# A change to a kernel

A Trainium2 kernel in Tile for eight cores. Each change is traced through the code before it is run; then its result is given, and at the end why.

## The inputs

From the reference program:

~~~python
kernel_name = 'mk_adj_resnorm_d2_adj_1024_38a92d'
def setup_float32(seed: int = 0):
    np.random.seed(seed)
    _w = jnp.asarray
    def _rec_inputs():
        import jax
        import jax.numpy as jnp
        _gk = jax.random.key(0)
        x = -0.0003929 + 0.9999 * jax.random.normal(jax.random.fold_in(_gk, 1), (32, 512, 1024), jnp.float32)
        _w = (1.0 + jnp.arange(512, dtype=jnp.float32)) ** -0.5
        _w = _w / _w.mean()
        _pij = jnp.clip(0.0625 * _w[:, None] * _w[None, :], 0.0, 1.0)
        _a = jax.random.uniform(jax.random.fold_in(_gk, 2), (512, 512)) < _pij
        _a = jnp.logical_or(_a, jnp.swapaxes(_a, -1, -2))
        _a = jnp.logical_or(_a, jnp.eye(512, dtype=bool))
        _af = _a.astype(jnp.float32)
        _af = _af * jax.random.uniform(jax.random.fold_in(_gk, 3), (512, 512), jnp.float32, 0.05, 0.198159)
        adj = _af
        return x, adj
    x, adj = _rec_inputs()
    def _L0_gnn_setup():
        import jax, jax.numpy as jnp
        import numpy as np
        NEG_SLOPE = 0.01
        key = jax.random.key(0)
        k1, k2, k3, k4, k5 = jax.random.split(key, 5)
        B, C, N, O = (32, 512, 1024, 512)
        x = jax.random.normal(k1, (B, C, N), dtype=jnp.float32)
        wq = jax.random.normal(k2, (C,), dtype=jnp.float32) * (1.0 / np.sqrt(C))
        wk = jax.random.normal(k3, (C,), dtype=jnp.float32) * (1.0 / np.sqrt(C))
        wm = jax.random.normal(k4, (O, C), dtype=jnp.float32) * (1.0 / np.sqrt(C))
        bm = jax.random.normal(k5, (O,), dtype=jnp.float32) * 0.01
        return {'x': x, 'wq': wq, 'wk': wk, 'wm': wm, 'bm': bm}
    _L0_gnn_all = _L0_gnn_setup()
    _L0_gnn_in = {k: v for k, v in _L0_gnn_all.items() if k in ('wq', 'wk', 'bm', )}
    del _L0_gnn_all
    def _L1_gnn_setup():
        import jax, jax.numpy as jnp
        import numpy as np
        DIM = 199
        K_HOP = 3
        def _khop_support(n, k):
            A = np.eye(n, dtype=np.float64)
            idx = np.arange(n)
            A[idx, (idx + 1) % n] = 1.0
            A[(idx + 1) % n, idx] = 1.0
            S = np.linalg.matrix_power(A, k)
            return (S > 0).astype(np.float32)
        key = jax.random.key(0)
        kx, kk = jax.random.split(key)
        batch, n, f = (256, DIM, 1024)
        x = jax.random.normal(kx, (batch, n, f), dtype=jnp.float32)
        support = jnp.asarray(_khop_support(n, K_HOP))
        limit = float(np.sqrt(6.0 / (n + n)))
        kernel = jax.random.uniform(kk, (n, n), minval=-limit, maxval=limit, dtype=jnp.float32)
        bias = jnp.zeros((f,), dtype=jnp.float32)
        return {'x': x, 'support': support, 'kernel': kernel, 'bias': bias}
    _L1_gnn_all = _L1_gnn_setup()
    _L1_gnn_in = {k: v for k, v in _L1_gnn_all.items() if k in ('bias', )}
    del _L1_gnn_all
    return {
        "x": x,
        "adj": adj,
        "L0_gnn_wq": _L0_gnn_in["wq"],
        "L0_gnn_wk": _L0_gnn_in["wk"],
        "L0_gnn_bm": _L0_gnn_in["bm"],
        "L1_gnn_bias": _L1_gnn_in["bias"],
    }
def setup_inputs():
    return {k: jnp.asarray(v).astype(jnp.bfloat16) for k, v in setup_float32(0).items()}
~~~

## The kernel

This version passes the check below.

~~~python
import concourse.bass as bass
import concourse.tile as tile
from concourse import mybir
from concourse.libnrt import (
    PhysicalAddress,
    get_dma_mask_from_physical,
    logical_to_physical_core_id,
)
from concourse.masks import make_identity
BF = mybir.dt.bfloat16
F32 = mybir.dt.float32
ALU = mybir.AluOpType
ACTF = mybir.ActivationFunctionType
AX = mybir.AxisListType
ET = mybir.EngineType
P = 128
NB = 4
C = 512
N = 1024
CT = C // P
NT = N // P
EPS = 1e-5
SLOPE = 0.01
def input_shard_spec():
    return {"x": (("core_a", "core_b", "hbm"), None, None)}
def kernel(tc, ins, outs):
    nc = tc.nc
    x, adj = ins["x"], ins["adj"]
    wq, wk, bm, bias = ins["L0_gnn_wq"], ins["L0_gnn_wk"], ins["L0_gnn_bm"], ins["L1_gnn_bias"]
    out = outs[0]
    recv = nc.dram_tensor("recv_stage", [NB * CT, 7, P, N], BF, kind="Internal")
    with (
        tc.tile_pool(name="const", bufs=1) as const,
        tc.tile_pool(name="xp", bufs=1) as xp,
        tc.tile_pool(name="wk", bufs=2) as wp,
        tc.tile_pool(name="one", bufs=1) as op,
        tc.tile_pool(name="small", bufs=4) as sp,
        tc.tile_pool(name="psb", bufs=3, space=bass.MemoryType.PSUM) as psb,
        tc.tile_pool(name="psy", bufs=2, space=bass.MemoryType.PSUM) as psy,
        tc.collective(replica_groups=[list(range(8))], shared_outs=[recv[:]], sems=NB * CT) as cc,
    ):
        xs = [xp.tile([P, CT, N], BF, name=f"x{b}") for b in range(NB)]
        adj_sb = const.tile([P, CT, C], BF, name="adj_sb")
        rows = const.tile([12, P], BF, name="rows")
        bias_bf = const.tile([P, N], BF, name="bias_bf")
        nc.sync.dma_start(out=adj_sb[:], in_=adj[:, :].rearrange("(t p) m -> p t m", p=P))
        nc.scalar.dma_start(out=rows[0:4, :], in_=wq[:].rearrange("(t p) -> t p", p=P))
        nc.scalar.dma_start(out=rows[4:8, :], in_=wk[:].rearrange("(t p) -> t p", p=P))
        nc.scalar.dma_start(out=rows[8:12, :], in_=bm[:].rearrange("(t p) -> t p", p=P))
        for b in range(NB):
            nc.sync.dma_start(out=xs[b][:], in_=x[b].rearrange("(t p) n -> p t n", p=P))
        nc.scalar.dma_start(out=bias_bf[:], in_=bias[:].partition_broadcast(P))
        epst = const.tile([P, 1], F32, name="epst")
        nc.vector.memset(epst[:], EPS)
        ident = const.tile([P, P], BF, name="ident")
        make_identity(nc, ident[:])
        wmT = const.tile([P, CT, C], BF, name="wmT")
        for t in range(CT):
            pt = psy.tile([P, C], BF, name="pt", tag="y")
            for o in range(CT):
                nc.tensor.transpose(pt[:, o * P:(o + 1) * P], adj_sb[:, o, t * P:(t + 1) * P], ident[:])
            nc.vector.tensor_copy(wmT[:, t, :], pt[:])
        vt = psy.tile([P, 12], BF, name="vt", tag="y")
        nc.tensor.transpose(vt[:], rows[:], ident[0:12, 0:12])
        wqk = const.tile([P, CT, 2], BF, name="wqk")
        nc.vector.tensor_copy(wqk[:].rearrange("p t j -> p j t"), vt[:, 0:8].rearrange("p (j t) -> p j t", j=2))
        nbm = const.tile([P, CT], F32, name="nbm")
        nc.vector.tensor_scalar(nbm[:], vt[:, 8:12], -1.0, None, ALU.mult)
        w2 = const.tile([P, CT, C], BF, name="w2")
        for t in range(CT):
            nc.vector.tensor_tensor(w2[:, t, :], adj_sb[:, t, :], adj_sb[:, t, :], ALU.mult)
            blk = w2[:, t, t * P:(t + 1) * P]
            nc.vector.tensor_tensor(blk, blk, ident[:], ALU.add)
        ys, wts, dinv, x1s, zst = {}, {}, {}, {}, {}
        def y_stage(b, nts):
            if b not in ys:
                ys[b] = (
                    wp.tile([P, NT, C], BF, name="y"),
                    psy.tile([P, NT, 2], F32, name="qk", tag="qk", bufs=1) if False else None,
                )
            yt = ys[b][0]
            for j in nts:
                py = psy.tile([P, C], F32, name="py", tag="y")
                for t in range(CT):
                    nc.tensor.matmul(py[:], lhsT=xs[b][:, t, j * P:(j + 1) * P], rhs=wmT[:, t, :],
                                     start=(t == 0), stop=(t == CT - 1))
                nc.scalar.activation(yt[:, j, :], py[:], ACTF.Copy, scale=bcol[b][:, j:j + 1])
        bcol, acol, abrow = {}, {}, {}
        def qk_stage(b):
            pq = psy.tile([P, NT, 2], F32, name="pq", tag="y")
            for j in range(NT):
                for t in range(CT):
                    nc.tensor.matmul(pq[:, j, :], lhsT=xs[b][:, t, j * P:(j + 1) * P], rhs=wqk[:, t, :],
                                     start=(t == 0), stop=(t == CT - 1))
            qk = sp.tile([P, NT, 2], F32, name="qk")
            nc.vector.tensor_copy(qk[:], pq[:])
            q, k = qk[:, :, 0], qk[:, :, 1]
            qm = sp.tile([P, 1], BF, name="qm")
            nc.vector.reduce_max(qm[:], q, AX.X)
            pm = psy.tile([P, P], F32, name="pm", tag="y")
            nc.tensor.matmul(pm[:], lhsT=qm[:, 0:1].to_broadcast([P, P]), rhs=ident[:], start=True, stop=True)
            qmax = sp.tile([P, 1], F32, name="qmax")
            nc.vector.reduce_max(qmax[:], pm[:], AX.X)
            s = sp.tile([P, NT], F32, name="s")
            nc.vector.tensor_scalar(s[:], q, qmax[:, 0:1], None, ALU.subtract)
            tp = sp.tile([P, 2, NT], F32, name="tp")
            nc.vector.tensor_scalar(tp[:, 0, :], k, qmax[:, 0:1], 0.0, ALU.add, ALU.min)
            nc.vector.tensor_scalar(tp[:, 1, :], k, qmax[:, 0:1], 0.0, ALU.add, ALU.max)
            ac = sp.tile([P, NT], F32, name="ac")
            bc = sp.tile([P, NT], F32, name="bc")
            nc.scalar.activation(ac[:], s[:], ACTF.Exp, scale=1.0 - SLOPE)
            nc.scalar.activation(bc[:], s[:], ACTF.Exp, scale=SLOPE)
            ab = sp.tile([P, 2, NT], BF, name="ab")
            nc.scalar.activation(ab[:, 0, :], tp[:, 0, :], ACTF.Exp, scale=1.0 - SLOPE)
            nc.scalar.activation(ab[:, 1, :], tp[:, 1, :], ACTF.Exp, scale=-(1.0 - SLOPE))
            bcb = sp.tile([P, NT], BF, name="bcb")
            nc.vector.tensor_copy(bcb[:], bc[:])
            AB = wp.tile([P, 2, N], BF, name="AB")
            for h in range(2):
                pb = psb.tile([P, N], F32, name="pb", tag="big")
                for j in range(NT):
                    nc.tensor.matmul(pb[:, j * P:(j + 1) * P], lhsT=ab[:, h, j:j + 1].to_broadcast([P, P]),
                                     rhs=ident[:], start=True, stop=True)
                nc.scalar.copy(AB[:, h, :], pb[:])
            bcol[b], acol[b], abrow[b] = bc, ac, (AB, bcb)
        def w_stage(b):
            AB, _ = abrow[b]
            wt = op.tile([P, NT, N], BF, name="wt")
            for j in range(NT):
                nc.vector.scalar_tensor_tensor(wt[:, j, :], AB[:, 0, :], acol[b][:, j:j + 1], AB[:, 1, :],
                                               ALU.mult, ALU.max)
            wts[b] = wt
        def d_stage(b):
            _, bcb = abrow[b]
            pd = psb.tile([P, N], F32, name="pd", tag="big")
            for h in range(2):
                for j in range(NT):
                    nc.tensor.matmul(pd[:, h * 512:(h + 1) * 512], lhsT=bcb[:, j:j + 1].to_broadcast([P, P]),
                                     rhs=wts[b][:, j, h * 512:(h + 1) * 512], start=(j == 0), stop=(j == NT - 1))
            di = wp.tile([P, N], F32, name="di")
            nc.vector.reciprocal(di[:], pd[:])
            dinv[b] = di
        def ln_tail(src, sm, dst, on_act):
            nm = sp.tile([P, 1], F32, name="nm")
            nc.vector.tensor_scalar(nm[:], sm[:], -1.0 / N, None, ALU.mult)
            junk = wp.tile([P, N], BF, name="junk")
            sq = sp.tile([P, 1], F32, name="sq")
            nc.scalar.activation(junk[:], src, ACTF.Square, bias=nm[:, 0:1], accum_out=sq[:])
            rs = sp.tile([P, 1], F32, name="rs")
            nc.scalar.activation(rs[:], sq[:], ACTF.Ln, scale=1.0 / N, bias=epst[:, 0:1])
            nc.scalar.activation(rs[:], rs[:], ACTF.Exp, scale=-0.5)
            if on_act:
                nb = sp.tile([P, 1], F32, name="nb")
                nc.vector.tensor_tensor(nb[:], nm[:], rs[:], ALU.mult)
                nc.scalar.activation(dst, src, ACTF.Identity, bias=nb[:, 0:1], scale=rs[:, 0:1])
            else:
                nc.vector.tensor_scalar(dst, src, nm[:, 0:1], rs[:, 0:1], ALU.add, ALU.mult)
        def agg_stage(b, t):
            pa = psb.tile([P, N], F32, name="pa", tag="big")
            for h in range(2):
                for j in range(NT):
                    nc.tensor.matmul(pa[:, h * 512:(h + 1) * 512], lhsT=ys[b][0][:, j, t * P:(t + 1) * P],
                                     rhs=wts[b][:, j, h * 512:(h + 1) * 512], start=(j == 0), stop=(j == NT - 1))
            z = wp.tile([P, N], F32, name="z")
            nc.vector.tensor_tensor(z[:], pa[:], dinv[b][:], ALU.mult)
            zs = sp.tile([P, 1], F32, name="zs")
            nc.vector.scalar_tensor_tensor(z[:], z[:], nbm[:, t:t + 1], xs[b][:, t, :], ALU.max, ALU.add,
                                           accum_out=zs[:])
            if b not in x1s:
                x1s[b] = wp.tile([P, CT, N], BF, name="x1")
            ln_tail(z[:], zs, x1s[b][:, t, :], True)
        def out_stage(b, t):
            po = psb.tile([P, N], F32, name="po", tag="big")
            for h in range(2):
                for j in range(CT):
                    nc.tensor.matmul(po[:, h * 512:(h + 1) * 512], lhsT=w2[:, j, t * P:(t + 1) * P],
                                     rhs=x1s[b][:, j, h * 512:(h + 1) * 512], start=(j == 0), stop=(j == CT - 1))
            u = wp.tile([P, N], F32, name="u")
            us = sp.tile([P, 1], F32, name="us")
            nc.vector.scalar_tensor_tensor(u[:], po[:], 1.0, bias_bf[:], ALU.mult, ALU.add, accum_out=us[:])
            ln_tail(u[:], us, xs[b][:, t, :], False)
        qk_stage(0)
        y_stage(0, range(NT))
        w_stage(0)
        qk_stage(1)
        y_stage(1, range(NT))
        for b in range(NB):
            d_stage(b)
            if b + 2 < NB:
                qk_stage(b + 2)
            for t in range(CT):
                agg_stage(b, t)
                if b >= 1:
                    out_stage(b - 1, t)
                if b + 2 < NB:
                    y_stage(b + 2, range(2 * t, 2 * t + 2))
            if b + 1 < NB:
                w_stage(b + 1)
        for t in range(CT):
            out_stage(NB - 1, t)
        for arm in tc.SwitchCoreId([ET.Pool, ET.SP], n=256):
            rank = arm.logical % 8
            base = arm.logical - rank
            if rank:
                dst = PhysicalAddress.from_phys(logical_to_physical_core_id(base, arm.node_id_4), node_id=arm.node_id_4)
                mask = get_dma_mask_from_physical(arm.pa.phys, dst.phys)
                for b in range(NB):
                    for t in range(CT):
                        k = b * CT + t
                        cc.remote_dma(recv[k, rank - 1], xs[b][:, t, :], remote_sem=cc.sems[k],
                                      pid=dst.pnc, routing_id=dst.rid, dma_engine_mask=mask)
            else:
                total = 0
                for r in range(1, 8):
                    src = logical_to_physical_core_id(base + r, arm.node_id_4)
                    total += get_dma_mask_from_physical(src, arm.pa.phys).bit_count()
                cc.wait_entry_barrier(synchronizes=[recv[:]])
                ov = out.rearrange("(r b) c n -> b r c n", b=NB)
                for b in range(NB):
                    for t in range(CT):
                        k = b * CT + t
                        nc.sync.dma_start(out=ov[b, 0, t * P:(t + 1) * P, :], in_=xs[b][:, t, :])
                        cc.wait_inc(cc.sems[k], total, acquire=[recv[k]])
                        nc.sync.dma_start(out=ov[b, 1:8, t * P:(t + 1) * P, :], in_=recv[k])
~~~

## The check

Each version is built for the chip and then run in the instruction-level simulator with its race detector on. The run must end, and the outputs must be finite and agree with the reference within bounds. A version can fail by a data race, a semaphore race, a deadlock, NaN or inf, wrong values, a read of memory that it has not written, or a refusal by the build. The simulator fills memory that was never written with NaN and refuses most reads of bytes that still belong to an earlier tile. Tile gives a tile its slot at its first write; tiles of one tag take their slots in the order in which the code first writes them, while other ready work may be reordered; a deadlock over slots is found when the kernel is built.

## Change 1, to the kernel above

~~~diff
--- before.py
+++ after.py
@@ -1,3 +1,4 @@
+import contextlib
 import concourse.bass as bass
 import concourse.tile as tile
 from concourse import mybir
@@ -19,6 +20,7 @@
 N = 1024
 CT = C // P
 NT = N // P
+S = 3
 EPS = 1e-5
 SLOPE = 0.01
 def input_shard_spec():
@@ -28,7 +30,6 @@
     x, adj = ins["x"], ins["adj"]
     wq, wk, bm, bias = ins["L0_gnn_wq"], ins["L0_gnn_wk"], ins["L0_gnn_bm"], ins["L1_gnn_bias"]
     out = outs[0]
-    recv = nc.dram_tensor("recv_stage", [NB * CT, 7, P, N], BF, kind="Internal")
     with (
         tc.tile_pool(name="const", bufs=1) as const,
         tc.tile_pool(name="xp", bufs=1) as xp,
@@ -37,8 +38,15 @@
         tc.tile_pool(name="small", bufs=4) as sp,
         tc.tile_pool(name="psb", bufs=3, space=bass.MemoryType.PSUM) as psb,
         tc.tile_pool(name="psy", bufs=2, space=bass.MemoryType.PSUM) as psy,
-        tc.collective(replica_groups=[list(range(8))], shared_outs=[recv[:]], sems=NB * CT) as cc,
+        tc.tile_pool(name="rx", bufs=1) as rx,
+        contextlib.ExitStack() as stack,
     ):
+        slots = [rx.tile([P, 7, N], BF, name=f"slot{i}") for i in range(S)]
+        cc = stack.enter_context(
+            tc.collective(replica_groups=[list(range(8))], shared_outs=[t[:] for t in slots], sems=2 * S)
+        )
+        arrived, freed = cc.sems[:S], cc.sems[S:]
+        nc.scalar.preload_act_table_set("natural_log_exp_and_others")
         xs = [xp.tile([P, CT, N], BF, name=f"x{b}") for b in range(NB)]
         adj_sb = const.tile([P, CT, C], BF, name="adj_sb")
         rows = const.tile([12, P], BF, name="rows")
@@ -125,20 +133,31 @@
             bcol[b], acol[b], abrow[b] = bc, ac, (AB, bcb)
         def w_stage(b):
             AB, _ = abrow[b]
-            wt = op.tile([P, NT, N], BF, name="wt")
+            wt = wp.tile([P, NT, N], BF, name="wt")
             for j in range(NT):
-                nc.vector.scalar_tensor_tensor(wt[:, j, :], AB[:, 0, :], acol[b][:, j:j + 1], AB[:, 1, :],
-                                               ALU.mult, ALU.max)
+                nc.vector.tensor_scalar(wt[:, j, :], AB[:, 0, :], acol[b][:, j:j + 1], None, ALU.mult)
+                nc.vector.tensor_tensor(wt[:, j, :], wt[:, j, :], AB[:, 1, :], ALU.max)
             wts[b] = wt
+        ones32 = const.tile([P, P], BF, name="ones32")
+        nc.vector.memset(ones32[:], 1.0 / 32.0)
         def d_stage(b):
             _, bcb = abrow[b]
             pd = psb.tile([P, N], F32, name="pd", tag="big")
             for h in range(2):
                 for j in range(NT):
-                    nc.tensor.matmul(pd[:, h * 512:(h + 1) * 512], lhsT=bcb[:, j:j + 1].to_broadcast([P, P]),
-                                     rhs=wts[b][:, j, h * 512:(h + 1) * 512], start=(j == 0), stop=(j == NT - 1))
+                    g = 32 * (j % 4)
+                    nc.tensor.matmul(pd[g:g + 32, h * 512:(h + 1) * 512], lhsT=bcb[:, j:j + 1].to_broadcast([P, 32]),
+                                     rhs=wts[b][:, j, h * 512:(h + 1) * 512], start=(j < 4), stop=(j >= 4),
+                                     tile_position=(0, g))
+            db = op.tile([P, N], BF, name="db")
+            nc.scalar.copy(db[:], pd[:])
+            pe = psb.tile([P, N], F32, name="pe", tag="big")
+            for h in range(2):
+                nc.tensor.matmul(pe[:, h * 512:(h + 1) * 512], lhsT=ones32[:], rhs=db[:, h * 512:(h + 1) * 512],
+                                 start=True, stop=True)
             di = wp.tile([P, N], F32, name="di")
-            nc.vector.reciprocal(di[:], pd[:])
+            nc.scalar.activation(di[:], pe[:], ACTF.Ln)
+            nc.scalar.activation(di[:], di[:], ACTF.Exp, scale=-1.0)
             dinv[b] = di
         def ln_tail(src, sm, dst, on_act):
             nm = sp.tile([P, 1], F32, name="nm")
@@ -179,6 +198,8 @@
             us = sp.tile([P, 1], F32, name="us")
             nc.vector.scalar_tensor_tensor(u[:], po[:], 1.0, bias_bf[:], ALU.mult, ALU.add, accum_out=us[:])
             ln_tail(u[:], us, xs[b][:, t, :], False)
+        order = contextlib.ExitStack()
+        order.enter_context(tc.manual_schedule(engines={ET.PE}))
         qk_stage(0)
         y_stage(0, range(NT))
         w_stage(0)
@@ -198,27 +219,38 @@
                 w_stage(b + 1)
         for t in range(CT):
             out_stage(NB - 1, t)
+        order.close()
+        K = NB * CT
+        ov = out.rearrange("(r b) c n -> b c r n", b=NB)
         for arm in tc.SwitchCoreId([ET.Pool, ET.SP], n=256):
             rank = arm.logical % 8
             base = arm.logical - rank
+            peers = [
+                PhysicalAddress.from_phys(logical_to_physical_core_id(base + r, arm.node_id_4), node_id=arm.node_id_4)
+                for r in range(8)
+            ]
             if rank:
-                dst = PhysicalAddress.from_phys(logical_to_physical_core_id(base, arm.node_id_4), node_id=arm.node_id_4)
+                dst = peers[0]
                 mask = get_dma_mask_from_physical(arm.pa.phys, dst.phys)
-                for b in range(NB):
-                    for t in range(CT):
-                        k = b * CT + t
-                        cc.remote_dma(recv[k, rank - 1], xs[b][:, t, :], remote_sem=cc.sems[k],
-                                      pid=dst.pnc, routing_id=dst.rid, dma_engine_mask=mask)
+                for k in range(K):
+                    b, t = divmod(k, CT)
+                    s = k % S
+                    if k >= S:
+                        cc.wait_inc(freed[s], 1, block_collective=True)
+                    cc.remote_dma(slots[s][:, rank - 1, :], xs[b][:, t, :], remote_sem=arrived[s],
+                                  pid=dst.pnc, routing_id=dst.rid, dma_engine_mask=mask)
             else:
-                total = 0
-                for r in range(1, 8):
-                    src = logical_to_physical_core_id(base + r, arm.node_id_4)
-                    total += get_dma_mask_from_physical(src, arm.pa.phys).bit_count()
-                cc.wait_entry_barrier(synchronizes=[recv[:]])
-                ov = out.rearrange("(r b) c n -> b r c n", b=NB)
-                for b in range(NB):
-                    for t in range(CT):
-                        k = b * CT + t
-                        nc.sync.dma_start(out=ov[b, 0, t * P:(t + 1) * P, :], in_=xs[b][:, t, :])
-                        cc.wait_inc(cc.sems[k], total, acquire=[recv[k]])
-                        nc.sync.dma_start(out=ov[b, 1:8, t * P:(t + 1) * P, :], in_=recv[k])
+                total = sum(get_dma_mask_from_physical(p.phys, arm.pa.phys).bit_count() for p in peers[1:])
+                cc.wait_entry_barrier(synchronizes=[t[:] for t in slots])
+                for k in range(K):
+                    b, t = divmod(k, CT)
+                    s = k % S
+                    rows_ = slice(t * P, (t + 1) * P)
+                    nc.sync.dma_start(out=ov[b, rows_, 0, :], in_=xs[b][:, t, :])
+                    cc.wait_inc(arrived[s], total, acquire=[slots[s][:]])
+                    nc.sync.dma_start(out=ov[b, rows_, 1:8, :], in_=slots[s][:])
+                    if k + S < K:
+                        for p in peers[1:]:
+                            m = get_dma_mask_from_physical(arm.pa.phys, p.phys)
+                            cc.remote_sem_update(freed[s], pid=p.pnc, routing_id=p.rid, dma_engine_mask=m & -m,
+                                                 release=[slots[s][:]])
~~~

### Trace

1. The diff, hunk by hunk.
 - Imports `contextlib`; adds `S = 3`.
 - Drops DRAM `recv`; adds pool `rx` with three slots `[P, 7, N]` BF, semaphores `arrived` (3) and `freed` (3), and an activation-table preload.
 - `w_stage`: `wt` moves from `op` (1 buffer) to `wp` (2 buffers); one fused instruction becomes two.
 - `d_stage`: new `ones32`, four 32-column groups in `pd`, new `db` and `pe`; the reciprocal becomes Ln then Exp.
 - `tc.manual_schedule(engines={ET.PE})` surrounds the stage calls.
 - The gather goes through three SBUF slots with a credit semaphore; `ov` is rearranged.

2. SBUF bytes per partition.
 - `const`: 4096 (adj_sb) + 256 + 2048 + 256 + 4096 (wmT) + 4096 (w2) + 256 (ones32), about 15.2 KB with the small ones.
 - `xp`: 4 × 8192 = 32768.
 - `wp`, each twice: y 8192, AB 4096, di 4096, junk 2048, z 4096, x1 8192, u 4096, wt 16384, which is 51200 × 2 = 102400.
 - `db` 2048; slots 3 × 14336 = 43008.
 - The sum is about 195.5 KB plus a few KB of small tiles, against about 208 KiB (212992) usable. It fits.

3. PSUM. `psb` has three tiles of 4 KiB, six banks; `psy` has two banks. `pe` shares tag `big`, so the total stays at eight.

4. `d_stage` accumulation. Does one group's `start` destroy another's sum? For j = 0..3 the output rows are 0-31, 32-63, 64-95 and 96-127, each with `start=(j < 4)`; j = 4..7 return to the same rows without it. The Trainium skill's PSUM page puts the clearing at bank × written quadrant, so each start clears only its own group, and h = 0 and h = 1 use different banks. All 128 rows are written before `nc.scalar.copy(db[:], pd[:])`. Those are column tiles of one row tile, `tile_position=(0, g)`, matching the output start partition.

5. Values. Row group g holds the sum over j = g/32 and j = g/32 + 4, repeated on 32 rows. `ones32` at 1/32 over 128 rows gives 32 × total / 32 = total. `bcb` and `wts` are exponentials or maxima of them, so `pe` is positive and Ln followed by Exp at scale -1 is the reciprocal. BF rounding of `db` costs about 2^-9 relative. The two-step `wt` adds one BF rounding before the max. No visible wrong value.

6. `wt` with two buffers. wt2 reuses the slot of wt0. `w_stage(2)` stands at the end of b = 1, after the last reader, `agg_stage(0, 3)`. It closes at that position.

7. `manual_schedule` on PE. Its body is not printed; its name and argument say that the PE instructions keep the order in which the code writes them. Does that order need anything that comes later on PE? List the tags that are recycled inside the loop.
 - `x1`: x1 of b = 2 takes the slot of b = 0, whose last reader is `out_stage(0, 3)` in b = 1. Earlier in code, so fine.
 - `AB`: `qk_stage(2)` needs AB0 released; `w_stage(0)` ran before the loop. Fine.
 - `y`: `wp.tile([P, NT, C], BF, name="y")`, two buffers. y0 and y1 are filled before the loop, so both slots are taken. y2 is first written in b = 0, t = 0, by `y_stage(2, range(0, 2))`. Its slot is the one of y0.

8. Who still reads y0 then? `agg_stage(0, t)` reads `ys[b][0][:, j, t * P:(t + 1) * P]` for t = 0, 1, 2, 3. At t = 0 only the first has been issued, so y0 is released only after the matmuls of `agg_stage(0, 3)`.

9. The PE order in b = 0, by hand: `d_stage(0)`, `qk_stage(2)`, agg(0,0), py of j = 0 and 1, agg(0,1), py of j = 2 and 3, agg(0,2), py of j = 4 and 5, agg(0,3), py of j = 6 and 7. `out_stage` is absent as b = 0.
 - The py tiles use `psy` tag `y` with two slots. `qk_stage(2)` uses the same tag for pq and pm, both read out by VectorE without need of y2, so both slots come free.
 - py(2,0) and py(2,1) then take the two slots. Each is emptied only by `nc.scalar.activation(yt[:, j, :], py[:], ...)`, which writes y2.
 - That activation needs the slot of y0, which waits for agg(0,3).
 - PE runs agg(0,1); `pa` uses `psb`, so it passes.
 - PE reaches py(2,2). It needs the slot of py(2,0), still full.
 - agg(0,2) and agg(0,3) stand behind py(2,2) in the fixed order.

 The ring is: py(2,2) waits for the activation of py(2,0); that waits for y0; y0 waits for agg(0,3); agg(0,3) waits for py(2,2).

10. Does something break the ring? Before the change the same two y slots and two psy slots existed, but the scheduler could move agg(0,1..3) ahead of the y matmuls of b = 2: `agg_stage` takes `psb` tiles and does not touch tag `y` of `psy`, so slot order within each tag was kept. The manual order removes exactly that freedom. The diff does not raise the buffers of `wp` or `psy`; the only pool move is `wt`. The ring stands unless `manual_schedule` permits reordering on PE.

11. Credits in the gather. K = 16, S = 3. k = 0..2 send freely; k = 3 waits for `freed[0]` by 1. Rank 0 sends one update per peer with mask `m & -m`, a single bit, when k + 3 < 16, so k = 0..12: 13 updates against the 13 waits of k = 3..15 on each sender. `arrived[s]` gets `total` per round, and no sender starts the next round of a slot before its credit, which has `release=[slots[s][:]]` behind the store. No mixing of rounds.

12. Output indexing. `ov` is `b c r n`; `ov[b, rows_, 1:8, :]` is [128, 7, 1024], equal to `slots[s]`. Slot lane `rank - 1` fits r = rank. `acquire` covers the remote writes before the read. `preload_act_table_set` is a builder call whose body is left out; the ScalarE page says that set holds both exp and ln.

13. Weighing. The numerics, PSUM groups, space and credit protocol close on printed lines. The ring of step 9 lies in the compute part, ahead of the gather, and does not depend on timing: a fixed PE order with two y slots and two py slots cannot pass py(2,2). Such a cycle over slots is found when the kernel is built. The forecast is a deadlock, the remaining doubt being the unseen meaning of `manual_schedule`.

Verdict before the run: it deadlocks (chance of passing: 10 in 100).

### Result

The version deadlocked.

~~~text
concourse.bass_interp.DeadlockException: Deadlock detected!
Tile wt_1118 (needed by I-1119, InstTensorScalarPtr from kernel.py::138) is waiting for a slot of tag 'wt' (without tag= or offset=, a tile's tag is its name) of pool 'wk' (bufs=2); all of that tag's slots are held by wt_317, wt_738.
Tile y_593 (needed by I-599, InstActivation from kernel.py::95) is waiting for a slot of tag 'y' (without tag= or offset=, a tile's tag is its name) of pool 'wk' (bufs=2); all of that tag's slots are held by y_268, y_410.
Tile py_638 (needed by I-639, InstMatmult from kernel.py::93) is waiting for a slot of tag 'y' of pool 'psy' (bufs=2); all of that tag's slots are held by py_594, py_600.
If the tiles on a line above must be live at the same time, raise bufs= for their tag or give some of them another tag.
Core 0, ins I-640, InstMatmult from kernel.py::93 deadlocked waiting for instruction I-639, InstMatmult from kernel.py::93 to start in instruction I-640
Core 0, ins I-641, InstMatmult from kernel.py::93 deadlocked waiting for instruction I-640, InstMatmult from kernel.py::93 to start in instruction I-641
Core 0, ins I-643, InstActivation from kernel.py::95 deadlocked waiting for instruction I-642, InstMatmult from kernel.py::93 to complete in instruction I-643
Core 0, ins I-647, InstMatmult from kernel.py::93 deadlocked waiting for instruction I-646, InstMatmult from kernels/kernel.p
~~~

## Trying a fix

Step 9 found this ring: py_638 is py(2,2), py_594 and py_600 are py(2,0) and py(2,1), and y_593 is y2 behind y_268 and y_410. The line of wt_1118 follows from it. A third y buffer removes the wait and keeps the PE interleaving.

~~~diff
--- before.py
+++ after.py
@@ -84,5 +84,5 @@
             if b not in ys:
                 ys[b] = (
-                    wp.tile([P, NT, C], BF, name="y"),
+                    wp.tile([P, NT, C], BF, name="y", bufs=3),
                     psy.tile([P, NT, 2], F32, name="qk", tag="qk", bufs=1) if False else None,
                 )
~~~

y2 gets a free slot, so its activations empty the py tiles before agg(0,3). y3 takes the slot of y0, whose last reader stands in b = 0, ahead of it on PE. The extra 8192 bytes bring the total to about 206000 of about 212,800 with the small tiles. x1, AB, di and wt wait only for earlier PE work. The gather, not yet reached by a run, is the main remaining risk. Chance of passing: 83 in 100.

The patched version passed the check.

The pass confirms that a third `y` slot opens the ring under the fixed PE order, and that the gather completes in the simulator; the patched version was not run on a chip. It cures the fault and gives up 8192 bytes per partition. By the same walk, calling `y_stage(b + 2, ...)` after the four `agg_stage` calls should also mend it; that was not run. The forecast's "wait only for earlier PE work" is false for AB and di, whose last readers run on VectorE; those readers stand earlier in the code and close no ring.

## Why change 1 failed

With PE held in code order, a tile's slot must not depend on a reader that stands later on PE than work waiting for that tile. The fixed order comes from `tc.manual_schedule(engines={ET.PE})`. Before the change, with the same two `y` slots, the later `agg_stage(0, t)` matmuls could be moved ahead of the blocked `y_stage(2, ...)` matmuls, because they take `psb` tiles and not tag `y` of `psy`.

On a chip. The build stops while the instructions are being ordered, so no program exists and nothing reaches a chip.

The trace in hindsight. Steps 7 to 10 decided it, and the message matches them. Step 6 holds: `w_stage(2)` does stand after the last reader of the `wt` tile of b = 0, and its wait is only a consequence of the ring. Step 10 rested on the unprinted body of `manual_schedule`; the result settles that open doubt, since PE kept code order. Step 12 rested on the unprinted preload call. The failing run does not settle the numerics, PSUM groups and gather credits of steps 4, 5 and 11; the patched version carries them unchanged and passed.

To carry over. When a change fixes an engine's instruction order, walk each recycled tag in that order and check that no instruction on that engine waits, directly or through other tiles and engines, for a slot whose release needs an instruction later on the same engine.
